# A change to a kernel

A Trainium2 kernel in Tile. Each change is traced through the code before it is run; then its result is given, and at the end why.

## The inputs

From the reference program:

~~~python
kernel_name = 'mk_seq_preln_d1_jaxref_r4_85541d'
_drawn_inputs = setup_inputs
def setup_inputs(seed: int=0):
    np.random.seed(seed)
    _w = jnp.asarray
    def _L0_attn_setup():
        import jax, jax.numpy as jnp
        import numpy as np
        B, T, D, H = (64, 128, 256, 256)
        key = jax.random.key(seed)
        k1, k2, k3 = jax.random.split(key, 3)
        scale = 0.02
        return {'x': jax.random.normal(k1, (B, T, D), dtype=jnp.float32), 'Wi': jax.random.normal(k2, (H, D), dtype=jnp.float32) * scale, 'bi': jnp.zeros((H,), dtype=jnp.float32), 'Wh': jax.random.normal(k3, (H, H), dtype=jnp.float32) * scale, 'bh': jnp.zeros((H,), dtype=jnp.float32)}
    _L0_attn_in = _L0_attn_setup()
    def _L0_ffn_setup():
        import jax, jax.numpy as jnp
        import numpy as np
        B, T, D = (4, 512, 256)
        H, DH, E, SEL = (8, 64, 5, 2)
        def _topk_mask(logits, k):
            _, idx = jax.lax.top_k(logits, k)
            return jnp.sum(jax.nn.one_hot(idx, logits.shape[-1], dtype=logits.dtype), axis=-2)
        key = jax.random.key(seed)
        ks = jax.random.split(key, 7)
        s = 0.02
        x = jax.random.normal(ks[0], (B, T, D), dtype=jnp.float32)
        Wq = jax.random.normal(ks[1], (D, H * DH), dtype=jnp.float32) * s
        Wk = jax.random.normal(ks[2], (D, H * DH), dtype=jnp.float32) * s
        Ws = jax.random.normal(ks[3], (D, H * E), dtype=jnp.float32) * s
        Wd = jax.random.normal(ks[4], (D, H * E), dtype=jnp.float32) * s
        Wv = jax.random.normal(ks[5], (E, D, DH), dtype=jnp.float32) * s
        Wo = jax.random.normal(ks[6], (E, DH, D), dtype=jnp.float32) * s
        return {'x': x, 'Wq': Wq, 'Wk': Wk, 'Ws': Ws, 'Wd': Wd, 'Wv': Wv, 'Wo': Wo}
    _L0_ffn_in = _L0_ffn_setup()
    _d = {'L0_attn_x': _L0_attn_in['x'], 'L0_attn_Wi': _L0_attn_in['Wi'], 'L0_attn_bi': _L0_attn_in['bi'], 'L0_attn_Wh': _L0_attn_in['Wh'], 'L0_attn_bh': _L0_attn_in['bh'], 'L0_ffn_Wq': _L0_ffn_in['Wq'], 'L0_ffn_Wk': _L0_ffn_in['Wk'], 'L0_ffn_Ws': _L0_ffn_in['Ws'], 'L0_ffn_Wd': _L0_ffn_in['Wd'], 'L0_ffn_Wv': _L0_ffn_in['Wv'], 'L0_ffn_Wo': _L0_ffn_in['Wo']}
    _x0 = _d['L0_attn_x']
    _d['L0_attn_x'] = jax.random.normal(jax.random.fold_in(jax.random.key(seed), 1), (2, 2048, 256), dtype=_x0.dtype)
    del _x0
    return _d
def setup_inputs(seed=0):
    import zlib
    import numpy as np
    out = dict(_drawn_inputs(seed))
    spreads = {'L0_attn_bi': (0.0, 0.1), 'L0_attn_bh': (0.0, 0.1)}
    factors = {'L0_ffn_Wq': 8.0,
     'L0_ffn_Wk': 8.0,
     'L0_ffn_Ws': 7.448,
     'L0_ffn_Wd': 5.795,
     'L0_ffn_Wv': 2.752,
     'L0_ffn_Wo': 2.773}
    for name, (base, spread) in spreads.items():
        noise = np.random.default_rng([zlib.crc32(name.encode()), seed]).standard_normal(out[name].shape)
        drawn = base * np.exp(spread * noise) if base else spread * noise
        out[name] = jnp.asarray(drawn.astype(out[name].dtype))
    for name, factor in factors.items():
        out[name] = (out[name] * factor).astype(out[name].dtype)
    return out
~~~

## The kernel

This version passes the check below.

~~~python
from contextlib import ExitStack
import concourse.bass as bass
import concourse.tile as tile
from concourse import mybir
from concourse.masks import make_identity
from concourse._compat import with_exitstack
F32 = mybir.dt.float32
I32 = mybir.dt.int32
AF = mybir.ActivationFunctionType
ALU = mybir.AluOpType
AX = mybir.AxisListType
P = 128
EPS = 1e-5
PSUM = bass.MemoryType.PSUM
@with_exitstack
def rnn_then_switchhead_kernel(
    ctx: ExitStack,
    tc: tile.TileContext,
    x: bass.AP,
    WiT: bass.AP,
    bi: bass.AP,
    WhT: bass.AP,
    bh: bass.AP,
    Wq: bass.AP,
    Wk: bass.AP,
    Ws: bass.AP,
    Wd: bass.AP,
    Wv: bass.AP,
    Wo: bass.AP,
    out: bass.AP,
):
    nc = tc.nc
    B, T, D = x.shape
    E, _, DH = Wv.shape
    H = Wq.shape[1] // DH
    KC = D // P
    NCH = T // P
    NP = H // 2
    QB = 512
    NQ = T // QB
    QS = QB // P
    ED = E * DH
    HE = H * E
    SCALE = float(DH) ** -0.5
    const = ctx.enter_context(tc.tile_pool(name="const", bufs=1))
    keep = ctx.enter_context(tc.tile_pool(name="keep", bufs=1))
    rw = ctx.enter_context(ExitStack())
    rconst = rw.enter_context(tc.tile_pool(name="rconst", bufs=1))
    xt = []
    for c in range(NCH):
        t = rconst.tile([P, B, D], F32, tag=f"x{c}", name=f"x{c}")
        xt.append(t)
    dram = ctx.enter_context(tc.tile_pool(name="dram", bufs=1, space=bass.MemoryType.DRAM))
    x1d = dram.tile([NCH, P, B, D], F32, name="x1d")
    xvd = dram.tile([B, NCH // 4, P, 4, DH, E], F32, name="xvd")
    def load_x(c):
        nc.sync.dma_start(
            out=xt[c], in_=x.rearrange("b (n s) d -> s n b d", s=NCH)[c]
        )
    load_x(0)
    wi = rconst.tile([P, KC, D], F32, name="wi")
    wh = rconst.tile([P, KC, D], F32, name="wh")
    bias = rconst.tile([P, 2, KC], F32, name="bias")
    bsum = rconst.tile([P, KC], F32, name="bsum")
    nc.scalar.dma_start(out=wi, in_=WiT.rearrange("(c p) h -> p c h", p=P))
    nc.scalar.dma_start(out=wh, in_=WhT.rearrange("(c p) h -> p c h", p=P))
    with nc.allow_non_contiguous_dma(reason="two columns of biases"):
        nc.scalar.dma_start(out=bias[:, 0, :], in_=bi.rearrange("(c p) -> p c", p=P))
        nc.scalar.dma_start(out=bias[:, 1, :], in_=bh.rearrange("(c p) -> p c", p=P))
    nc.vector.tensor_tensor(bsum, bias[:, 0, :], bias[:, 1, :], ALU.add)
    ident = const.tile([P, P], F32, name="ident")
    make_identity(nc, ident)
    for c in range(1, NCH):
        load_x(c)
    wsd = const.tile([P, KC, 2 * HE], F32, name="wsd")
    nc.scalar.dma_start(out=wsd[:, :, 0:HE], in_=Ws.rearrange("(c p) g -> p c g", p=P))
    nc.scalar.dma_start(out=wsd[:, :, HE:], in_=Wd.rearrange("(c p) g -> p c g", p=P))
    wq = const.tile([P, KC, H * DH], F32, name="wq")
    wk = const.tile([P, KC, H * DH], F32, name="wk")
    wv = const.tile([P, KC, E, DH], F32, name="wv")
    wo = const.tile([P, (ED + P - 1) // P, D], F32, name="wo")
    nc.sync.dma_start(out=wq, in_=Wq.rearrange("(c p) h -> p c h", p=P))
    nc.sync.dma_start(out=wk, in_=Wk.rearrange("(c p) h -> p c h", p=P))
    for kc in range(KC):
        nc.sync.dma_start(
            out=wv[:, kc], in_=Wv[:, kc * P : (kc + 1) * P, :].rearrange("e p k -> p e k")
        )
    wo_rows = Wo.rearrange("e k d -> (e k) d")
    o_chunks = [(i, min(P, ED - i)) for i in range(0, ED, P)]
    for i, (r0, n) in enumerate(o_chunks):
        nc.sync.dma_start(out=wo[0:n, i, :], in_=wo_rows[r0 : r0 + n, :])
    fold = const.tile([P, DH], F32, name="fold")
    nc.vector.tensor_tensor(fold, ident[:, 0:DH], ident[:, DH:P], ALU.add)
    ones32 = const.tile([P, 32], F32, name="ones32")
    nc.vector.memset(ones32, 1.0)
    lower = const.tile([P, E, E], F32, name="lower")
    nc.vector.memset(lower, 0.0)
    for e in range(1, E):
        nc.vector.memset(lower[:, e, 0:e], 1.0)
    xn2T = keep.tile([P, KC, B, T], F32, name="xn2T")
    gates_all = keep.tile([P, NCH, B, 2 * HE], F32, name="gates_all")
    gates = [gates_all[:, c] for c in range(NCH)]
    def layer_norm(pool, dst, src, nm):
        st = pool.tile([P, B, 6], F32, tag="ln_st", name=f"st{nm}")
        mv = pool.tile([P, B, 2], F32, tag="ln_mv", name=f"mv{nm}")
        for b in range(B):
            nc.vector.bn_stats(st[:, b, :], src[:, b, :])
            nc.vector.bn_aggr(mv[:, b, :], st[:, b, :])
        v = pool.tile([P, B], F32, tag="ln_v", name=f"v{nm}")
        nc.vector.tensor_scalar(v, mv[:, :, 1], EPS, None, ALU.add)
        half = pool.tile([P, B], I32, tag="ln_i", name=f"i{nm}")
        nc.vector.tensor_scalar(half, v.bitcast(I32), 1, None, ALU.logical_shift_right)
        y = pool.tile([P, B], I32, tag="ln_y", name=f"y{nm}")
        nc.vector.tensor_scalar(y, half, -1.0, float(0x5F3759DF), ALU.mult, ALU.add)
        y = y.bitcast(F32)
        for n in range(4):
            a = pool.tile([P, B], F32, tag="ln_a", name=f"a{nm}_{n}")
            nc.vector.scalar_tensor_tensor(a, y, -0.5, y, ALU.mult, ALU.mult)
            h = pool.tile([P, B], F32, tag="ln_h", name=f"h{nm}_{n}")
            nc.vector.tensor_tensor(h, a, v, ALU.mult)
            z = pool.tile([P, B], F32, tag="ln_z", name=f"z{nm}_{n}")
            nc.vector.scalar_tensor_tensor(z, h, 1.5, y, ALU.add, ALU.mult)
            y = z
        for b in range(B):
            nc.vector.tensor_scalar(
                dst[:, b, :],
                src[:, b, :],
                mv[:, b, 0:1],
                y[:, b : b + 1],
                ALU.subtract,
                ALU.mult,
            )
    S = NCH
    NS = P
    rst = rw.enter_context(tc.tile_pool(name="rst", bufs=1))
    xi = rst.tile([P, KC, S, B, NS], F32, name="xi")
    hs = rst.tile([P, KC, S, B, NS], F32, name="hs")
    ends = rst.tile([P, KC, B, NS + 1], F32, name="ends")
    ones = rst.tile([P, 1], F32, name="ones")
    nc.vector.memset(ends, 0.0)
    nc.vector.memset(ones, 1.0)
    with tc.tile_pool(name="prep", bufs=2) as pp, tc.tile_pool(
        name="lna", bufs=3
    ) as lnp, tc.tile_pool(name="ps_xi", bufs=4, space=PSUM) as ps_xi, tc.tile_pool(
        name="ps_t", bufs=2, space=PSUM
    ) as ps_t:
        for c in range(NCH):
            xn = pp.tile([P, B, D], F32, tag="xn", name=f"xn{c}")
            layer_norm(lnp, xn, xt[c], f"a{c}")
            tp = ps_t.tile([P, KC, B, P], F32, tag="tp", name=f"tpa{c}")
            for kc in range(KC):
                for b in range(B):
                    nc.tensor.transpose(
                        tp[:, kc, b, :], xn[:, b, kc * P : (kc + 1) * P], ident
                    )
            xnT = pp.tile([P, KC, B, P], F32, tag="xnT", name=f"xnT{c}")
            nc.vector.tensor_copy(xnT, tp)
            for mc in range(KC):
                px = ps_xi.tile([P, B, P], F32, tag="px", name=f"px{c}_{mc}")
                for kc in range(KC):
                    nc.tensor.matmul(
                        px.rearrange("p b n -> p (b n)"),
                        lhsT=wi[:, kc, mc * P : (mc + 1) * P],
                        rhs=xnT[:, kc].rearrange("p b n -> p (b n)"),
                        start=kc == 0,
                        stop=kc == KC - 1,
                    )
                nc.scalar.activation(
                    xi[:, mc, c], px, AF.Identity, bias=bsum[:, mc : mc + 1]
                )
    TOL = 4 * 2.0**-23
    with tc.tile_pool(name="step", bufs=3) as sp, tc.tile_pool(
        name="ps_h", bufs=1, space=PSUM
    ) as ps_h, tc.tile_pool(name="ps_c", bufs=1, space=PSUM) as ps_c:
        def run(nm, from_zero, keep_states):
            prev = None if from_zero else (lambda kc, b: ends[:, kc, b, 0:NS])
            for s in range(S):
                dst = {}
                if keep_states:
                    h = hs[:, :, s]
                elif s == S - 1:
                    h = ends[:, :, :, 1:]
                else:
                    h = sp.tile([P, KC, B, NS], F32, tag="h", name=f"h{nm}_{s}")
                for b in range(B):
                    if prev is None:
                        for mc in range(KC):
                            nc.scalar.activation(h[:, mc, b, :], xi[:, mc, s, b, :], AF.Tanh)
                        continue
                    ph = [
                        ps_h.tile([P, NS], F32, tag=f"ph{b}_{mc}", name=f"ph{nm}_{s}_{b}_{mc}")
                        for mc in range(KC)
                    ]
                    pre = sp.tile([P, KC, NS], F32, tag=f"pre{b}", name=f"pre{nm}_{s}_{b}")
                    for mc in range(KC):
                        for kc in range(KC):
                            nc.tensor.matmul(
                                ph[mc],
                                lhsT=wh[:, kc, mc * P : (mc + 1) * P],
                                rhs=prev(kc, b),
                                start=kc == 0,
                                stop=kc == KC - 1,
                            )
                        nc.vector.tensor_tensor(
                            pre[:, mc, :], ph[mc], xi[:, mc, s, b, :], ALU.add
                        )
                        nc.scalar.activation(h[:, mc, b, :], pre[:, mc, :], AF.Tanh)
                prev = lambda kc, b, h=h: h[:, kc, b, :]
        run("a", True, False)
        run("b", False, True)
        N = KC * B * NS
        off = sp.tile([P, KC, B, NS], F32, tag="off", bufs=1, name="off")
        nc.vector.tensor_tensor(off, hs[:, :, S - 1], ends[:, :, :, 1:], ALU.subtract)
        good = sp.tile([P, KC, B, NS], F32, tag="good", bufs=1, name="good")
        nc.vector.tensor_scalar(good, off, TOL, None, ALU.is_le)
        nc.vector.scalar_tensor_tensor(good, off, -TOL, good, ALU.is_ge, ALU.mult)
        count = sp.tile([P, 1], F32, tag="count", bufs=1, name="count")
        nc.vector.tensor_reduce(count, good.rearrange("p c b n -> p (c b n)"), AX.X, ALU.add)
        pc = ps_c.tile([1, 1], F32, tag="pc", name="pc")
        nc.tensor.matmul(pc, lhsT=count, rhs=ones, start=True, stop=True)
        again = sp.tile([1, 1], I32, tag="again", bufs=1, name="again")
        nc.vector.tensor_scalar(again, pc, float(P * N) - 0.5, None, ALU.is_lt)
        flag = nc.values_load(again[0:1, 0:1], min_val=0, max_val=1)
        with tc.If(flag > 0):
            with tc.For_i(0, NS - 2, 1):
                nc.vector.tensor_copy(ends[:, :, :, 1:], hs[:, :, S - 1])
                run("c", False, True)
    with tc.tile_pool(name="rnn", bufs=2) as rp, tc.tile_pool(
        name="ln", bufs=3
    ) as lnp, tc.tile_pool(name="ps_tb", bufs=2, space=PSUM) as ps_t, tc.tile_pool(
        name="ps_g", bufs=2, space=PSUM
    ) as ps_g:
        def after(c):
            x1 = xt[c]
            xn = rp.tile([P, B, D], F32, tag="xn2", name=f"xn2_{c}")
            gl = rp.tile([P, B, 2 * HE], F32, tag="gl", name=f"gl{c}")
            def residual():
                tp = ps_t.tile([P, B, KC, P], F32, tag="tp", name=f"tpb{c}")
                for b in range(B):
                    for kc in range(KC):
                        nc.tensor.transpose(
                            tp[:, b, kc, :],
                            hs[:, kc, c, b, :],
                            ident,
                        )
                nc.vector.tensor_tensor(
                    x1, x1, tp.rearrange("p b c d -> p b (c d)"), ALU.add
                )
                nc.sync.dma_start(out=x1d[c], in_=x1)
            def norm():
                layer_norm(lnp, xn, x1, f"b{c}")
            def turn():
                tp = ps_t.tile([P, KC, B, P], F32, tag="tp", name=f"tpc{c}")
                for kc in range(KC):
                    for b in range(B):
                        nc.tensor.transpose(
                            tp[:, kc, b, :], xn[:, b, kc * P : (kc + 1) * P], ident
                        )
                nc.vector.tensor_copy(xn2T[:, :, :, c * P : (c + 1) * P], tp)
            def logits():
                pg = ps_g.tile([P, B, 2 * HE], F32, tag="pg", name=f"pg{c}")
                for b in range(B):
                    for kc in range(KC):
                        nc.tensor.matmul(
                            pg[:, b, :],
                            lhsT=xn2T[:, kc, b, c * P : (c + 1) * P],
                            rhs=wsd[:, kc, :],
                            start=kc == 0,
                            stop=kc == KC - 1,
                        )
                nc.vector.tensor_copy(gl, pg)
            def choose():
                G = B * 2 * H
                g = gl.rearrange("p b (h e) -> p (b h) e", e=E)
                other = g.unsqueeze(2).to_broadcast([P, G, E, E])
                own = g.unsqueeze(3).to_broadcast([P, G, E, E])
                gt = rp.tile([P, G, E, E], F32, tag="gt", bufs=1, name=f"gt{c}")
                eq = rp.tile([P, G, E, E], F32, tag="eq", bufs=1, name=f"eq{c}")
                nc.vector.tensor_tensor(gt, other, own, ALU.is_gt)
                nc.vector.tensor_tensor(eq, other, own, ALU.is_equal)
                eqf = eq.rearrange("p g e f -> p g (e f)")
                nc.vector.tensor_tensor(
                    eqf,
                    eqf,
                    lower.rearrange("p e f -> p (e f)").unsqueeze(1).to_broadcast([P, G, E * E]),
                    ALU.mult,
                )
                nc.vector.tensor_tensor(gt, gt, eq, ALU.add)
                rank = rp.tile([P, G, E], F32, tag="rank", name=f"rank{c}")
                nc.vector.tensor_reduce(rank, gt, AX.X, ALU.add)
                nc.vector.tensor_scalar(
                    gates[c].rearrange("p b (h e) -> p (b h) e", e=E),
                    rank,
                    1.5,
                    None,
                    ALU.is_lt,
                )
                sg = rp.tile([P, B, HE], F32, tag="sg", name=f"sg{c}")
                nc.scalar.activation(sg, gl[:, :, 0:HE], AF.Sigmoid)
                nc.vector.tensor_tensor(
                    gates[c][:, :, 0:HE], gates[c][:, :, 0:HE], sg, ALU.mult
                )
            return [residual, norm, turn, logits, choose]
        for c in range(NCH):
            for f in after(c):
                f()
    rw.close()
    U_T = NCH // 4
    LAG = U_T + 2
    RING = 2 * (LAG + 1) + 2
    big = ctx.enter_context(tc.tile_pool(name="big", bufs=1))
    ap = ctx.enter_context(tc.tile_pool(name="attn", bufs=2))
    ps_s = ctx.enter_context(tc.tile_pool(name="ps_s", bufs=2, space=PSUM))
    ps_o = ctx.enter_context(tc.tile_pool(name="ps_o", bufs=1, space=PSUM))
    ps_m = ctx.enter_context(tc.tile_pool(name="ps_m", bufs=2, space=PSUM))
    def misc(shape, nm):
        return ps_m.tile(shape, F32, tag="m", name=nm)
    heads = [(b, h) for b in range(B) for h in range(H)]
    units = [(i, n) for i in range(len(heads)) for n in range(NQ)]
    NT = len(units) * U_T
    k_of, v_of, q_of, xq_of, y_of = {}, {}, {}, {}, {}
    ring, m_of, mm_of, mx_of, top_of, o_of, den_of = {}, {}, {}, {}, {}, {}, {}
    HC = NCH // 2
    def keys(i, part):
        b, h = heads[i]
        if part == 0:
            k_of[i] = ap.tile([P, HC, P], F32, tag="k", name=f"k{i}")
        pk = misc([P, HC // 2, P], f"pk{i}_{part}")
        c0 = part * HC
        xc = xn2T[:, :, b, :].rearrange("p k (c o n) -> p k c o n", o=2, n=P)
        for kc in range(KC):
            for o in range(2):
                nc.tensor.matmul(
                    pk[o * DH : (o + 1) * DH],
                    lhsT=wk[:, kc, h * DH : (h + 1) * DH],
                    rhs=xc[:, kc, c0 // 2 : (c0 + HC) // 2, o, :],
                    start=kc == 0,
                    stop=kc == KC - 1,
                )
        nc.scalar.copy(k_of[i][:, c0 // 2 : (c0 + HC) // 2, :], pk)
    def queries(i, part):
        b, h = heads[i]
        pq = misc([P, QB], f"pq{i}_{part}")
        for kc in range(KC):
            for o in range(2):
                n = 2 * part + o
                nc.tensor.matmul(
                    pq[o * DH : (o + 1) * DH, :],
                    lhsT=wq[:, kc, h * DH : (h + 1) * DH],
                    rhs=xn2T[:, kc, b, n * QB : (n + 1) * QB],
                    start=kc == 0,
                    stop=kc == KC - 1,
                )
        q = ap.tile([P, QB], F32, tag="q", name=f"q{i}_{part}")
        qs = ap.tile([P, QB], F32, tag="qs", name=f"qs{i}_{part}")
        nc.scalar.mul(q, pq, SCALE)
        nc.sync.dma_start(out=qs[0:DH, :], in_=q[DH:P, :])
        nc.sync.dma_start(out=qs[DH:P, :], in_=q[0:DH, :])
        q_of[i, 2 * part] = (q, qs)
        q_of[i, 2 * part + 1] = (qs, q)
    def experts(b, c):
        if c % 4 == 0:
            xq_of["x", b] = ap.tile([P, 4, DH, E], F32, tag="xw", bufs=1, name=f"xw{b}_{c}")
        pv = misc([P, E, DH], f"pv{b}_{c}")
        for kc in range(KC):
            nc.tensor.matmul(
                pv.rearrange("p e k -> p (e k)"),
                lhsT=xn2T[:, kc, b, c * P : (c + 1) * P],
                rhs=wv[:, kc].rearrange("p e k -> p (e k)"),
                start=kc == 0,
                stop=kc == KC - 1,
            )
        nc.scalar.copy(xq_of["x", b][:, c % 4], pv.rearrange("p e k -> p k e"))
        if c % 4 == 3:
            nc.sync.dma_start(out=xvd[b, c // 4], in_=xq_of["x", b])
    def fetch(i, part):
        xq = ap.tile([P, 4, DH, E], F32, tag="xq", bufs=1, name=f"xq{i}_{part}")
        nc.sync.dma_start(out=xq, in_=xvd[heads[i][0], part])
        xq_of[i, part] = xq
    def mix(i, part):
        b, h = heads[i]
        if part == 0:
            v_of[i] = ap.tile([P, NCH, DH], F32, tag="v", name=f"v{i}")
        w = gates_all[:, 4 * part : 4 * part + 4, b, h * E : (h + 1) * E]
        pr = ap.tile([P, 4, DH, E], F32, tag="pr", bufs=1, name=f"pr{i}_{part}")
        nc.vector.tensor_tensor(
            pr, xq_of.pop((i, part)), w.unsqueeze(2).to_broadcast([P, 4, DH, E]), ALU.mult
        )
        xq_of["p", i, part] = pr
    def mix_sum(i, part):
        pr = xq_of.pop(("p", i, part))
        nc.vector.tensor_reduce(v_of[i][:, 4 * part : 4 * part + 4, :], pr, AX.X, ALU.add)
    def scores(t):
        i, n = units[t // HC]
        c = t % HC
        ss = ps_s.tile([P, 2, QB], F32, tag="s", name=f"s{t}")
        for o in range(2):
            half = slice(o * DH, (o + 1) * DH)
            nc.tensor.matmul(
                ss[:, o, :],
                lhsT=k_of[i][half, c, :],
                rhs=q_of[i, n][o][half, :],
                start=True,
                stop=True,
            )
        return ss
    def stage(t, ss):
        p = ap.tile([P, 2, QB], F32, tag="p", bufs=RING, name=f"p{t}")
        nc.scalar.copy(p, ss)
        ring[t] = p
    def largest(t, ss):
        u, c = t // HC, t % HC
        if c == 0:
            return
        if c == 1:
            m_of[u] = ap.tile([P, 2, QB], F32, tag="mx", bufs=1, name=f"m{u}")
        nc.vector.tensor_tensor(m_of[u], ss, ring[t - 1] if c == 1 else m_of[u], ALU.max)
        if c == HC - 1:
            mm_of[u] = ap.tile([P, QB], F32, tag="mm", bufs=1, name=f"mm{u}")
            m = m_of.pop(u)
            nc.vector.tensor_tensor(mm_of[u], m[:, 0, :], m[:, 1, :], ALU.max)
    def turn_max(u):
        pm = misc([P, QS, P], f"pm{u}")
        mm = mm_of.pop(u)
        for s in range(QS):
            nc.tensor.transpose(pm[:, s, :], mm[:, s * P : (s + 1) * P], ident)
        mx_of[u] = (pm, ap.tile([P, QS], F32, tag="mq", name=f"mq{u}"))
    def reduce_max(u):
        pm, mq = mx_of[u]
        nc.vector.tensor_reduce(mq, pm, AX.X, ALU.max)
    def spread_max(u):
        _, mq = mx_of.pop(u)
        pt = misc([P, QS, P], f"pt{u}")
        for s in range(QS):
            nc.tensor.transpose(pt[:, s, :], mq[:, s : s + 1].to_broadcast([P, P]), ident)
        top_of[u] = ap.tile([P, QB], F32, tag="top", name=f"top{u}")
        nc.scalar.copy(top_of[u], pt.rearrange("p s q -> p (s q)"))
    def subtract(t):
        u, c = t // HC, t % HC
        p = ring[t]
        nc.gpsimd.tensor_tensor(
            p, p, top_of[u].unsqueeze(1).to_broadcast([P, 2, QB]), ALU.subtract
        )
    def exponential(t):
        nc.scalar.activation(ring[t], ring[t], AF.Exp)
    def products(t):
        u, c = t // HC, t % HC
        i, _ = units[u]
        if c == 0:
            o_of[u] = ps_o.tile([P, QB], F32, tag="o", name=f"o{u}")
        for o in range(2):
            nc.tensor.matmul(
                o_of[u][o * DH : (o + 1) * DH, :],
                lhsT=v_of[i][:, 2 * c + o, :],
                rhs=ring[t][:, o, :],
                start=c == 0,
                stop=c == HC - 1,
            )
    def sums(t):
        u, c = t // HC, t % HC
        if c == 0:
            den_of[u] = ps_o.tile([P, QB], F32, tag="d", name=f"d{u}")
        for g in range(4):
            nc.tensor.matmul(
                den_of[u][32 * g : 32 * (g + 1), :],
                lhsT=ones32,
                rhs=ring[t + g // 2][:, g % 2, :],
                start=c == 0,
                stop=c == HC - 2,
                tile_position=(0, 32 * g),
            )
        ring.pop(t)
        ring.pop(t + 1)
    def take(u):
        os = ap.tile([P, QB], F32, tag="os", bufs=1, name=f"os{u}")
        nc.scalar.copy(os, o_of.pop(u))
        o_of["s", u] = os
    def take_sums(u):
        ds = ap.tile([P, QB], F32, tag="ds", bufs=1, name=f"ds{u}")
        nc.scalar.copy(ds, den_of.pop(u))
        den_of["s", u] = ds
    def close(u):
        i, n = units[u]
        b, h = heads[i]
        os, ds = o_of.pop(("s", u)), den_of.pop(("s", u))
        pd = misc([P, QS, P], f"pd{u}")
        for s in range(QS):
            nc.tensor.transpose(pd[:, s, :], ds[:, s * P : (s + 1) * P], ident)
        po = misc([P, QS, DH], f"po{u}")
        for s in range(QS):
            nc.tensor.matmul(
                po[:, s, :], lhsT=os[:, s * P : (s + 1) * P], rhs=fold, start=True, stop=True
            )
        den = ap.tile([P, QS], F32, tag="den", name=f"den{u}")
        nc.vector.tensor_reduce(
            den, pd.rearrange("p s (g r) -> p s g r", r=32)[:, :, :, 0], AX.X, ALU.add
        )
        rec = ap.tile([P, QS], F32, tag="rec", name=f"rec{u}")
        nc.vector.reciprocal(rec, den)
        mask = gates_all[:, n * QS : (n + 1) * QS, b, HE + h * E : HE + (h + 1) * E]
        mr = ap.tile([P, QS, E], F32, tag="mr", name=f"mr{u}")
        nc.vector.tensor_tensor(
            mr, mask, rec.unsqueeze(2).to_broadcast([P, QS, E]), ALU.mult
        )
        if h == 0:
            y_of[b, n] = ap.tile([P, QS, E, DH], F32, tag="y", bufs=NQ, name=f"y{b}_{n}")
        y = y_of[b, n]
        pr = y if h == 0 else ap.tile([P, QS, E, DH], F32, tag="pro", bufs=1, name=f"pro{u}")
        nc.vector.tensor_tensor(
            pr,
            po.unsqueeze(2).to_broadcast([P, QS, E, DH]),
            mr.unsqueeze(3).to_broadcast([P, QS, E, DH]),
            ALU.mult,
        )
        o_of["p", u] = (y, pr)
    def gather(u):
        y, pr = o_of.pop(("p", u))
        if y is not pr:
            nc.vector.tensor_tensor(y, y, pr, ALU.add)
    yT_of = {}
    def turn_out(b, c):
        yf = y_of[b, c // QS][:, c % QS].rearrange("p e k -> p (e k)")
        py = misc([P, len(o_chunks), P], f"py{b}_{c}")
        for k, (r0, m) in enumerate(o_chunks):
            nc.tensor.transpose(py[0:m, k, :], yf[:, r0 : r0 + m], ident)
        yT = ap.tile([P, len(o_chunks), P], F32, tag="yT", bufs=1, name=f"yT{b}_{c}")
        full = sum(m == P for _, m in o_chunks)
        nc.scalar.copy(yT[:, 0:full, :], py[:, 0:full, :])
        for k, (r0, m) in enumerate(o_chunks):
            if m < P:
                nc.scalar.copy(yT[0:m, k, :], py[0:m, k, :])
        z = ap.tile([P, D], F32, tag="z", name=f"z{b}_{c}")
        nc.sync.dma_start(out=z, in_=x1d[c, :, b, :])
        yT_of[b, c] = (yT, z)
    def project_out(b, c):
        yT, z = yT_of.pop((b, c))
        pz = misc([P, D], f"pz{b}_{c}")
        for k, (r0, m) in enumerate(o_chunks):
            nc.tensor.matmul(
                pz,
                lhsT=yT[0:m, k, :],
                rhs=wo[0:m, k, :],
                start=k == 0,
                stop=k == len(o_chunks) - 1,
            )
        nc.vector.tensor_tensor(z, pz, z, ALU.add)
        nc.sync.dma_start(out=out[b].rearrange("(n s) d -> s n d", s=NCH)[c], in_=z)
    before, behind = {}, {}
    def at(table, T, f, *a):
        table.setdefault(T, []).append(lambda: f(*a))
    H_T = NQ * U_T
    for i, (b, h) in enumerate(heads):
        T0 = i * H_T
        if i > 0:
            at(before, T0 - 2 * U_T + 1, keys, i, 0)
            at(before, T0 - 2 * U_T + 3, queries, i, 0)
            at(before, T0 - U_T + 1, keys, i, 1)
        at(before, T0 + 1, queries, i, 1)
        for part in range(4):
            T = T0 + LAG - 4 * U_T + U_T * part if i > 0 else T0 + part + 1
            at(behind, T - 1, fetch, i, part)
            at(before, T, mix, i, part)
            at(before, T + 1 if i > 0 else T, mix_sum, i, part)
        if h == H - 3 and b + 1 < B:
            for c in range(NCH):
                at(behind, T0 + c, experts, b + 1, c)
    for u, (i, n) in enumerate(units):
        b, h = heads[i]
        T1 = (u + 1) * U_T
        at(before, T1, turn_max, u)
        at(before, T1, reduce_max, u)
        at(behind, T1, spread_max, u)
        at(behind, T1 + LAG, close, u)
        at(before, T1 + LAG + 1, gather, u)
        if h == H - 1:
            for s in range(QS):
                at(behind, T1 + LAG + 1 + s, turn_out, b, n * QS + s)
                at(before, T1 + LAG + 2 + s, project_out, b, n * QS + s)
    with tc.manual_schedule():
        keys(0, 0)
        queries(0, 0)
        keys(0, 1)
        for c in range(NCH):
            experts(0, c)
        for T in range(NT + LAG + U_T + 4):
            new = [t for t in (2 * T, 2 * T + 1) if T < NT]
            sub = [t for t in (2 * (T - LAG + 1), 2 * (T - LAG + 1) + 1) if 0 <= t < 2 * NT]
            old = [t for t in (2 * (T - LAG), 2 * (T - LAG) + 1) if 0 <= t < 2 * NT]
            u_old = (T - LAG) // U_T - 1
            done = (T - LAG) % U_T == 0 and 0 <= u_old < len(units)
            if done:
                take(u_old)
            if old:
                exponential(old[1])
            for t in new:
                ss = scores(t)
                stage(t, ss)
                largest(t, ss)
            if done:
                take_sums(u_old)
            for t in sub:
                subtract(t)
            for f in before.pop(T, []):
                f()
            for t in old:
                products(t)
            if old:
                sums(old[0])
            if sub:
                exponential(sub[0])
            for f in behind.pop(T, []):
                f()
        assert not before and not behind
def kernel(
    L0_attn_x,
    L0_attn_Wi,
    L0_attn_bi,
    L0_attn_Wh,
    L0_attn_bh,
    L0_ffn_Wq,
    L0_ffn_Wk,
    L0_ffn_Ws,
    L0_ffn_Wd,
    L0_ffn_Wv,
    L0_ffn_Wo,
):
    import numpy as np
    import concourse.bacc as bacc
    from concourse.bass_utils import run_bass_kernel_spmd
    ins = {
        "x": L0_attn_x,
        "WiT": np.asarray(L0_attn_Wi).T,
        "bi": L0_attn_bi,
        "WhT": np.asarray(L0_attn_Wh).T,
        "bh": L0_attn_bh,
        "Wq": L0_ffn_Wq,
        "Wk": L0_ffn_Wk,
        "Ws": L0_ffn_Ws,
        "Wd": L0_ffn_Wd,
        "Wv": L0_ffn_Wv,
        "Wo": L0_ffn_Wo,
    }
    nc = bacc.Bacc("TRN2", target_bir_lowering=False, num_devices=1)
    arrays, args = {}, []
    for name, a in ins.items():
        a = np.ascontiguousarray(a)
        arrays[f"in_{name}"] = a
        args.append(
            nc.dram_tensor(f"in_{name}", a.shape, mybir.dt.from_np(a.dtype), kind="ExternalInput").ap()
        )
    o = nc.dram_tensor("out_0", tuple(L0_attn_x.shape), F32, kind="ExternalOutput").ap()
    with tile.TileContext(nc) as tc:
        rnn_then_switchhead_kernel(tc, *args, o)
    r = run_bass_kernel_spmd(nc, [arrays], core_ids=[0])
    return r.results[0]["out_0"]
~~~

## The check

Each version is built for the chip and then run in the instruction-level simulator with its race detector on. The run must end, and the outputs must be finite and agree with the reference within bounds. A version can fail by a data race, a semaphore race, a deadlock, NaN or inf, wrong values, a read of memory that it has not written, or a refusal by the build. The simulator fills memory that was never written with NaN and refuses most reads of bytes that still belong to an earlier tile. Tile gives a tile its slot at its first write; tiles of one tag take their slots in the order in which the code first writes them, while other ready work may be reordered; a deadlock over slots is found when the kernel is built.

## Change 1, to the kernel above

~~~diff
--- before.py
+++ after.py
@@ -557,10 +557,10 @@
             at(before, T0 - U_T + 1, keys, i, 1)
         at(before, T0 + 1, queries, i, 1)
         for part in range(4):
-            T = T0 + LAG - 4 * U_T + U_T * part if i > 0 else T0 + part + 1
+            T = T0 + U_T * (part - 3) if i > 0 else T0 + part + 1
             at(behind, T - 1, fetch, i, part)
-            at(before, T, mix, i, part)
-            at(before, T + 1 if i > 0 else T, mix_sum, i, part)
+            at(behind, T, mix, i, part)
+            at(before, T + 1, mix_sum, i, part)
         if h == H - 3 and b + 1 < B:
             for c in range(NCH):
                 at(behind, T0 + c, experts, b + 1, c)
~~~

### Trace

1. The one hunk, line by line.
 - `T = T0 + U_T * (part - 3) if i > 0` replaces `T0 + LAG - 4 * U_T + U_T * part`. It moves `fetch`, `mix` and `mix_sum` of heads i > 0, touching tags `xq`, `pr` and `v`.
 - `at(behind, T, mix, ...)` moves the multiply, which writes `pr` and reads `xq`, to the end of the step.
 - `at(before, T + 1, mix_sum, ...)` now applies to head 0 too. It reads `pr` and writes `v`.

2. Constants: B=2, T=2048, H=8, DH=64, E=5, NCH=16, U_T=4, LAG=6, HC=8, H_T=16, NT=256. Old T for i > 0 was T0-10, T0-6, T0-2, T0+2. New T is T0-12, T0-8, T0-4, T0. Each part moves two steps earlier.

3. Do the values arrive in time? Head i's products run from step T0+6, where c=0,1 read V chunks 0..3 (part 0). Part 3 is read at T0+9. The new part 3 sum is at T0+1, and head 0's is at step 5. Every write precedes its read, so this closes in the change's favour.

4. Is `xvd` written before the earlier fetch? Batch 1's `experts` run behind steps 80..95 (head 5), and the last store is at 95. Head 8 has T0=128, so its first fetch is at T-1=115. For head 0, `experts(0, c)` all run before the loop. Closed.

5. Head 0 alone, `xq` (bufs=1) and `pr` (bufs=1). `fetch` of part p is behind step p, `mix` behind p+1, `mix_sum` before p+2. In `behind[1]`, `mix(0,0)` is registered during part 0 and `fetch(0,1)` during part 1, so the slot is read before it is refilled. `mix_sum(0,0)` is before step 2 and `mix(0,1)` behind step 2. Head 0 alone closes.

6. Where heads 0 and 1 meet: head 1 has T0=16, so part 0 has T=4. That puts `fetch(1,0)` behind 3, `mix(1,0)` behind 4 and `mix_sum(1,0)` before 5. Head 0 part 3 also has T=4, with the same three places. Head 0 registers first:
 - `behind[3]`: `mix(0,2)`, `fetch(0,3)`, `fetch(1,0)`
 - `behind[4]`: `mix(0,3)`, `mix(1,0)`, then `spread_max(0)`
 - `before[5]`: `mix_sum(0,3)`, `mix_sum(1,0)` (among others)

7. `xq` with one slot: `fetch(0,3)` fills it, then `fetch(1,0)` asks for the same slot in the same step. Its release needs `mix(0,3)`, written one step later. In code order the second fetch wants a slot whose last reader has not been placed.

8. `pr` with one slot: `mix(0,3)` writes it, and `mix(1,0)` writes the next `pr` tile directly after. The first tile is released by `mix_sum(0,3)`, i.e. `nc.vector.tensor_reduce(v_of[i]...)`, in `before[5]`. Both are VectorE instructions. The Trainium skill (PSUM page, engine instructions) states that the VectorE queue is strict FIFO. With code order kept, `mix(1,0)` waits for an instruction queued behind it on its own engine, and that wait never ends.

9. Could the scheduler reorder `mix_sum(0,3)` ahead? The section is under `with tc.manual_schedule():`, whose body is not printed. Its name, and the hand-placed before/behind tables, point to code order being kept. Under free reordering the reduction would be ready and the clash would dissolve. This is the remaining doubt.

10. Did the old schedule avoid this? Head 1 part 0 had T=6: fetch behind 5, mix before 6. Head 0 part 3 had its mix and sum both before 4. There was no overlap, so the crossing is new.

11. Steady state, `v` (two slots): `v_of[i]` is first written at `mix_sum(i,0)`, before step T0-11. The slot belongs to head i-2, whose last products are at step T0-16-1+6 = T0-11. In the loop `for f in before.pop(T, [])` comes ahead of `for t in old: products(t)`. For head 2 (T0=32) the write is at step 21, before the products of t=30,31 in step 21 that still read `v_of[0]`. This is another slot request ahead of the last reader. Formerly the write was at T0-9, two steps after that reader.

12. Other places: later heads fetch at T0-13, -9, -5, -1, one `xq` at a time. Head i+1's first T is T0+4 while head i's last is T0, so no further `xq` or `pr` clash arises. Python keys (`xq_of[i, part]`, `("p", i, part)`) are distinct, so no KeyError. Shapes, engines and space are unchanged.

13. Weighing: values and addresses stay right, and Tile guards slot reuse, so neither stale data nor a race is expected. The first obstacle is the single `xq` slot in `behind[3]`, then `pr` in `behind[4]`, then `v` at step 21. All are waits on work placed later in a hand-ordered section. The forecast is a slot deadlock found at build.

Verdict before the run: it deadlocks (chance of passing: 7 in 100).

### Result

The version deadlocked.

~~~text
DeadlockException: Deadlock detected!
Tile xq1_1_3579 (needed by I-3580, InstDMACopy from kernel.py::378) is waiting for a slot of tag 'xq' of pool 'attn' (bufs=1); all of that tag's slots are held by xq1_0_3476.
Tile pr1_0_3501 (needed by I-3502, InstTensorTensor from kernel.py::386) is waiting for a slot of tag 'pr' of pool 'attn' (bufs=1); all of that tag's slots are held by pr0_3_3498.
Tile s12_3528 (needed by I-3529, InstMatmult from kernel.py::399) is waiting for a slot of tag 's' of pool 'ps_s' (bufs=2); all of that tag's slots are held by s10_3510, s11_3516.
If the tiles on a line above must be live at the same time, raise bufs= for their tag or give some of them another tag.
  line 652, in kernel: with tile.TileContext(nc) as tc:
~~~

## Trying a fix

Step 8 found it: pr1_0 (`mix(1,0)`) wants the one `pr` slot held by pr0_3, whose release, `mix_sum(0,3)`, follows on VectorE. Thus xq1_0 is unread and `largest(10)` keeps s10. Head 0 needs its sum between those multiplies; the `before, T + 1` line is at fault.

~~~diff
--- before.py
+++ after.py
@@ -561,5 +561,8 @@
             at(behind, T - 1, fetch, i, part)
             at(behind, T, mix, i, part)
-            at(before, T + 1, mix_sum, i, part)
+            if i > 0:
+                at(before, T + 1, mix_sum, i, part)
+            else:
+                at(behind, T, mix_sum, i, part)
         if h == H - 3 and b + 1 < B:
             for c in range(NCH):
~~~

`behind[4]` now holds `mix(0,3)`, `mix_sum(0,3)`, `mix(1,0)`, `spread_max(0)`, so the `pr` slot is free in time; head 0's last sum still precedes step 6. No space is added. The remaining risk is `v`: `mix_sum(2,0)` before step 21 waits for products 30 and 31 of the same step. Those run on TensorE and need nothing VectorE does later, so that wait should end, as the granted xq1_0 request did. Chance of passing: 88 in 100.

The patched version passed the check.

The pass confirms that moving head 0's `mix_sum` ahead of `mix(1,0)` ends the deadlock, and that the wait for a `v` slot at step 21 clears, as forecast; the patched version was not run on a chip. The patch removes the fault itself: each `pr` tile of head 0 is now read before the next `pr` tile is written. It gives up head 0's gap between multiply and sum, a small part of the change. Heads i > 0 keep the new schedule.

## Why change 1 failed

The rule comes from the code and the message: where code order is kept, a first write that takes over a slot has to come after the last use of the tile that holds the slot, when both are on the same engine. With `bufs=1` that tile is the previous one of the tag. Before the change, head 0's part 3 had its multiply and its sum before step 4, and head 1's part 0 multiplied before step 6, so each `pr` tile was read before the next one was written.

On a chip. The build stops while the instructions are being ordered, so no program exists and nothing reaches a chip.

The trace in hindsight. The forecast was right, and step 8 decided it.

Step 13 is false where it says "The first obstacle is the single `xq` slot in `behind[3]`". That wait crosses engines and ends once `mix(0,3)` runs; the message shows xq1_0 already holding the slot, and the `xq` waiter is xq1_1. The patched version still places both fetches in `behind[3]` and passes.

Step 13 also counts `v` at step 21 as an obstacle. The order in step 11 is correct, but the awaited `products` are on TensorE, and the patched version keeps that order for i > 0 and passes.

Step 9 rested on the unprinted body of `manual_schedule`; the deadlock fits code order being kept.

Step 6 is false in the aside "(among others)": `before[5]` holds only `mix_sum(0,3)` and `mix_sum(1,0)`. Nothing in the argument rests on it.

To carry over. When hand-placed work is shifted, list for each tag it touches the first write of every tile and the last read of the tile whose slot it takes, above all where a special first iteration meets the general formula. Where code order is kept, a wait on a later instruction of the same engine deadlocks. A wait on another engine clears if what it awaits is not itself stuck and needs nothing that stands behind the waiting instruction.
